# A change to a kernel

A Trainium2 kernel in raw Bass. Each change is traced through the code before it is run; then its result is given, and at the end why.

## The inputs

From the reference program:

~~~python
kernel_name = 'mk_flamingo_gated_d2_seqx_r4_2a418d'
~~~

The reference program's inputs, by name, type and shape:

~~~text
x: float32 [8, 100, 256]
ctx_768: float32 [8, 361, 192]
mask_BxS2_bk0: bool [8, 361]
g_xattn: float32 [2]
g_ffn: float32 [2]
L0_xattn_Wq: float32 [256, 512]
L0_xattn_Wk: float32 [192, 512]
L0_xattn_Wv: float32 [192, 512]
L0_xattn_Wo: float32 [512, 256]
L0_xattn_bo: float32 [256]
L0_ffn_wf: float32 [256, 256]
L0_ffn_uf: float32 [256, 256]
L0_ffn_bf: float32 [256]
L0_ffn_wi: float32 [256, 256]
L0_ffn_ui: float32 [256, 256]
L0_ffn_bi: float32 [256]
L0_ffn_wc: float32 [256, 256]
L0_ffn_uc: float32 [256, 256]
L0_ffn_bc: float32 [256]
L0_ffn_wo: float32 [256, 256]
L0_ffn_uo: float32 [256, 256]
L0_ffn_bo: float32 [256]
L0_ffn_in_c: float32 [256]
L1_xattn_ln_x_g: float32 [192]
L1_xattn_ln_x_b: float32 [192]
L1_xattn_ln_l_g: float32 [256]
L1_xattn_ln_l_b: float32 [256]
L1_xattn_qn_g: float32 [64]
L1_xattn_kn_g: float32 [64]
L1_xattn_Wq: float32 [256, 256]
L1_xattn_Wkv: float32 [512, 192]
L1_xattn_Wlkv: float32 [512, 256]
L1_xattn_Wo: float32 [256, 256]
L1_xattn_bo: float32 [256]
L1_ffn_router_w: float32 [32, 256]
L1_ffn_router_bias: float32 [32]
L1_ffn_gate_w: float32 [32, 128, 256]
L1_ffn_up_w: float32 [32, 128, 256]
L1_ffn_down_w: float32 [32, 256, 128]
L1_ffn_sgate_w: float32 [512, 256]
L1_ffn_sup_w: float32 [512, 256]
L1_ffn_sdown_w: float32 [256, 512]
~~~

## The kernel

This version passes the check below. Parts that the changes do not touch are left out, as marked.

~~~python
import concourse.bass as bass
from concourse import mybir
from contextlib import ExitStack
NB = 8
S = 100
D = 256
KD = D // 128
C = 192
CR = C - 128
L = 361
LT = 3
LP = LT * 128
LR = L - 2 * 128
H0 = 8
H1 = 4
DH = 64
I0 = H0 * DH
I1 = H1 * DH
NK1 = LP + S
NE = 32
NSH = 4
TOK = NB * S
HALF = TOK // 2
BIG = 1e30
class Jobs:
    def __init__(self, banks, seq):
        self.banks = banks
        self.at, self.kind, self.count, self.high = {}, {}, {}, {}
# ... lines 29 to 31 left out
        for n, (key, kind) in enumerate(seq):
# ... lines 33 to 40 left out
    def bank(self, key):
        return self.banks[self.at[key] % len(self.banks)]
    def done(self, key):
        return self.at[key] + 1
    def emptied(self, key):
        return self.count[key]
# ... lines 47 to 49 left out
def build(nc, x, ctx, ctx_t, mask, rows, gate_rows, cols, w0, wo0, wffn, wlat, wctx, wo1, wrt, wmoe, ident_in, sel_in, out):
    F = mybir.dt.float32
    R = mybir.dt.float32r
    BF = mybir.dt.bfloat16
# ... lines 54 to 56 left out
    LE = L + 1
    with ExitStack() as stack, ExitStack() as early, ExitStack() as mid, ExitStack() as late:
        def sb(name, shape, dt=F, where=stack):
            return where.enter_context(nc.sbuf_tensor(name, shape, dt))
        def sem(name):
# ... lines 62 to 73 stand in the diff
        unit = sb("unit", [128, 1])
        nhalf = sb("nhalf", [128, 16])
        X = sb("X", [S, NB, D])
        xnfull = sb("XN", [128, NB * D])
        XN = xnfull[0:S, :].rearrange("p (b n) -> p b n", b=NB)
        WH = sb("WH", [128, 8 * KD * D], R)
        WL = sb("WL", [128, 8 * KD * D], R)
        Wrt = sb("Wrt", [128, KD, NE])
        P = sb("P", [S, 3, 512])
        PTs = sb("PTs", [128, 2, 4 * S])
        osb = sb("osb", [S, 2, I0])
        oTh = sb("oTh", [128, 2, 4, S], R)
        oTl = sb("oTl", [128, 2, 4, S], R)
        bn = sb("bn", [S, 6])
        bnc = sb("bnc", [128, LT, 6])
        MV = sb("MV", [128, 4, NB, 2])
        RS = sb("RS", [128, 4, NB])
# ... lines 91 to 100 left out
        bob = sb("bob", [S, 3, D])
        lmax = sb("lmax", [S, NB])
        lsum = sb("lsum", [S, NB])
        lrec = sb("lrec", [S, NB])
        def halves(t, lo, hi, k):
            return t[:, lo:hi].rearrange("p (k n) -> p k n", k=k)
        WF = [t[:, :].rearrange("p (g k n) -> p g k n", g=8, k=KD) for t in (WH, WL)]
# ... lines 108 to 128 stand in the diff
        v1flat = V1[:, :, :, :].rearrange("p b t n -> p (b t n)")
        ctok = xnfull[:, 0:2 * LT * C].rearrange("p (s t n) -> p s t n", s=2, t=LT)
        cval = xnfull[:, 2 * LT * C:2 * LT * C + 2 * LP].rearrange("p (k n) -> p k n", k=2)
        cells = [sb(n, [128, KD, S], R, mid) for n in ("cellH", "cellL")]
        mask8 = sb("mask8", [1, NB, L], mybir.dt.uint8, mid)
# ... lines 134 to 144 left out
        after = mid
# ... lines 146 to 165 left out
        w3f = take(v1flat, NB * 3 * NE, S).rearrange("p (b i n) -> p b i n", b=NB, i=3)
        w3b = take(v1flat, NB * 3 * NE // 2, S).bitcast(BF).rearrange("p (b n) -> p b n", b=NB)
        wT3 = take(v1flat, TOK // 2, 96).bitcast(BF)
# ... lines 169 to 181 stand in the diff
                 "st1", "rs1", "xn1", "j2", "e2a", "e2v", "h2",
                 "gated", "sigd", "tand", "celld", "cell_hi", "cell_lo",
                 "cst", "crs", "cnd", "cvald", "cnh", "cnl", "ksqd", "kss", "knd", "wctx_split", "lat_hi", "lat_lo",
                 "st2", "rs2", "z2d", "zh", "zl", "j3", "e3a", "e3v", "h3", "qss", "qknd",
                 "st3", "rs3", "y4", "j4", "e4v", "lsub", "lexp", "w3r",
# ... lines 187 to 210 stand in the diff
            if t + 1 < NB:
                seq += [(("ct", t + 1, i), "dve") for i in range(LT)]
            if t > 0:
                seq += [(("kt", t - 1, i), "dve") for i in range(LT)]
        J2 = Jobs([bank[0], bank[1], bank[6], bank[7]], seq)
# ... lines 216 to 218 left out
        seq = []
# ... lines 220 to 225 left out
        HEADS0 = NB * H0
        SBANK = [bank[2], bank[3], bank[6]]
        block = stack.enter_context(nc.Block())
        @block.sync
        def _(sp):
            def load_ct(b):
                s = b % 2
                if b >= 2:
                    sp.wait_ge(ct_split, 2 * (b - 1))
                sp.dma_start(cT[:, s, :, :], ctx_t[:, b, :].rearrange("(k p) n -> p k n", p=128)).then_inc(ld_ct[s], 16)
            def load_ck(b):
                s = b % 2
# ... lines 238 to 263 stand in the diff
                load_ck(b)
            sp.wait_ge(j2, len(J2.left))
            sp.wait_ge(cell_lo, NB + 1)
            sp.dma_start(rawlat[:, 0:6 * D].rearrange("p (k n) -> p k n", k=KD), wlat.rearrange("(k p) n -> p k n", p=128)).then_inc(ld_lat, 16)
            sp.dma_start(rawlat[:, 6 * D:8 * D].rearrange("p (k n) -> p k n", k=KD), wo1.rearrange("(k p) n -> p k n", p=128)).then_inc(ld_lat, 16)
            sp.wait_ge(pvd, HEADS0 + NB * H1)
# ... lines 270 to 284 left out
        def _(pool):
            chain = [0]
            def own(ins):
                chain[0] += 1
                ins.then_inc(plink, 1)
                pool.wait_ge(plink, chain[0])
            def split(dst, src, done):
                own(pool.tensor_copy(dst[0], src))
# ... lines 293 to 349 stand in the diff
                power(rstdc[:, s, :], mvc[:, s, :, 1], LT).then_inc(crs, 1)
# ... lines 351 to 403 left out
        def _(pe):
            def empty(jobs, key, ev):
                before = jobs.before(key)
                if before:
                    pe.wait_ge(ev[before[0]], before[1])
            def emptied(jobs, key, ev):
                eng, n = jobs.emptied(key)
                pe.wait_ge(ev[eng], n)
# ... lines 412 to 414 left out
            def product(dst, w, v, start, stop, skip=False):
                pe.matmul(dst, w[0], v[0], start=start, stop=False, skip_group_check=skip)
                pe.matmul(dst, w[0], v[1], start=False, stop=False, skip_group_check=skip)
                return pe.matmul(dst, w[1], v[0], start=False, stop=stop, skip_group_check=skip)
# ... lines 419 to 438 left out
            def values(g, h, bt, vals, rows_):
# ... lines 440 to 447 left out
            def heads(n, g0, sc, pv, tiles):
# ... lines 449 to 454 left out
                pv(n - 1)
            def turn_rows(jobs, key, sem_out, src, n):
# ... lines 457 to 547 stand in the diff
                for i in range(LT):
                    key = ("ct", b, i)
# ... lines 550 to 552 left out
                    m.then_inc(j2, 1)
# ... lines 554 to 587 left out
            def gates_c(t):
                pe.wait_ge(cell_hi, t + 1)
                for low in range(2):
                    if low:
                        pe.wait_ge(cell_lo, t + 1)
                    for g in range(3):
                        for m in range(KD):
                            for k in range(KD):
# ... lines 596 to 599 left out
                                else:
                                    for half in w:
                                        pe.matmul(gate_out(t, g, m), half, cells[0][:, k, :], start=False, stop=False,
# ... lines 603 to 610 stand in the diff
                gates_c(t)
# ... lines 612 to 619 left out
            pe.wait_ge(e2v, J2.total["dve"])
# ... lines 621 to 627 stand in the diff
                    key = ("hx", b)
                    empty(J3, key, E3)
                    dst = J3.bank(key)[0:S, 0:D]
# ... lines 631 to 646 left out
                def sc(h):
                    o = 64 * (h % 2)
                    score(HEADS0 + r * H1 + h, qT1[o:o + 64, r, h // 2, :], kT1[o:o + 64, r, h // 2, :], NK1, maskb[0:1, r, :])
                def pv(h):
                    values(HEADS0 + r * H1 + h, h, NB + r, lambda i, k: V1[0:k, r, i, h * DH:(h + 1) * DH], [128, 128, 128, S])
# ... lines 652 to 760 left out
        def _(act):
            def job(sem_in, jobs, key):
# ... lines 763 to 769 stand in the diff
                if g >= 3:
                    act.wait_ge(ptd, g - 2)
                act.activation(P[:, g % 3, 0:nk], SBANK[g % 3][0:S, 0:nk], ACT.Exp, bias=nmax[:, g:g + 1],
                               accum_out=esum[:, g:g + 1]).then_inc(expd, 1)
            def turned(g, tiles):
                act.wait_ge(ptd, g + 1)
                if g >= 2:
                    act.wait_ge(pvd, g - 1)
                copy(PTs[:, g % 2, 0:tiles * S], bank[4 + g % 2][:, 0:tiles * S]).then_inc(pt_a, 1)
            def heads(n, g0, nk, tiles):
                for h in range(n):
                    if (g0 + h) % 2 == 0:
                        turned(g0 + h, tiles)
                    if h + 3 < n:
# ... lines 784 to 818 stand in the diff
                    act.wait_ge(j2, J2.done(("kv", b - 1, LT - 1)))
                copy(cnT[0][:, :, :], cval).then_inc(cnh, 1)
# ... lines 821 to 916 left out
        def _(dve):
            chain = [0]
            def own(ins):
                chain[0] += 1
                ins.then_inc(link, 1)
                dve.wait_ge(link, chain[0])
            def job(sem_in, jobs, key):
                dve.wait_ge(sem_in, jobs.done(key))
            def stats(src, p, b, done):
# ... lines 926 to 930 left out
                dve.tensor_scalar(mv[:, 1:2], mv[:, 1:2], 1e-5, None, ALU.add).then_inc(done, 1)
            def standardise(b, p):
                return dve.tensor_scalar(XN[:, b, :], X[:, b, :], MV[0:S, p, b, 0:1], RS[0:S, p, b:b + 1], ALU.subtract, ALU.mult)
            def low(jobs, key, hsem, dst, src, hi):
                dve.wait_ge(hsem, jobs.high[key])
# ... lines 936 to 960 stand in the diff
                dve.wait_ge(scored, g + 1)
                dve.tensor_reduce(nmax[:, g:g + 1], SBANK[g % 3][0:S, 0:nk], AX.X, ALU.max, negate=True).then_inc(maxed, 1)
            def turned(g, tiles):
                dve.wait_ge(ptd, g + 1)
                dve.wait_ge(pvd, g - 1) if g >= 2 else None
                dve.tensor_copy(PTs[:, g % 2, 0:tiles * S], bank[4 + g % 2][:, 0:tiles * S]).then_inc(pt_v, 1)
            def heads(n, g0, nk, tiles):
                for h in range(n):
                    if (g0 + h) % 2:
                        turned(g0 + h, tiles)
                    if h + 3 < n:
                        maximum(g0 + h + 3, nk)
            def normalise(bt, g0, n):
# ... lines 974 to 980 left out
            def output(jobs, j, h, e, b, gain, n):
                s = b % 2
                key = ("ot", b)
                src = chunks(jobs.bank(key)[:, 0:n * S], n)
                low(jobs, key, h, oTl[:, s, 0:n, :], src, oTh[:, s, 0:n, :]).then_inc(e, 1)
                key = ("wo", b)
                job(j, jobs, key)
# ... lines 988 to 1028 stand in the diff
                dve.tensor_copy(cells[0][:, :, :], cell[:, t % 2, :, :]).then_inc(cell_hi, 1)
                dve.wait_ge(cell_hi, t + 1)
                dve.tensor_tensor(cells[1][:, :, :], cell[:, t % 2, :, :], cells[0][:, :, :].bitcast(F), ALU.subtract).then_inc(cell_lo, 1)
# ... lines 1032 to 1071 left out
            def key_turn(b):
                for i in range(LT):
                    key = ("kt", b, i)
                    job(j2, J2, key)
                    dve.tensor_copy(kT1[:, b, :, i * 128:(i + 1) * 128], chunks(J2.bank(key)[:, 0:D], KD)).then_inc(e2v, 1)
            dve.wait_ge(j1, len(J1.left))
# ... lines 1078 to 1088 stand in the diff
            context_stats(1)
# ... lines 1090 to 1114 left out
            for r in ROUNDS:
# ... lines 1116 to 1162 left out
                if real(r + 2):
# ... lines 1164 to 1166 left out
                    dve.tensor_scalar(ssq[:, b, :], ssq[:, b, :], 1.0 / DH, 1e-16, ALU.mult, ALU.max).then_inc(qss, 1)
                if real(r):
                    heads(H1, HEADS0 + r * H1, NK1, 4)
                    normalise(NB + r, HEADS0 + r * H1, H1)
# ... lines 1171 to 1177 stand in the diff
            def router_2():
                dve.wait_ge(lexp, 1)
# ... lines 1180 to 1255 left out
    def chunks(w):
        return w.reshape(-1, KD, 128, 128).transpose(0, 2, 1, 3).reshape(-1, 128, D)
# ... lines 1258 to 1293 left out
~~~

## The check

Each version is built for the chip and then run in the instruction-level simulator with its race detector on. The run must end, and the outputs must be finite and agree with the reference within bounds. A version can fail by a data race, a semaphore race, a deadlock, NaN or inf, wrong values, a read of memory that it has not written, or a refusal by the build. The simulator fills memory that was never written with NaN and refuses most reads of bytes that still belong to an earlier tile.

## Change 1, to the kernel above

~~~diff
--- before.py
+++ after.py
@@ -62,12 +62,12 @@
             return stack.enter_context(nc.semaphore(name))
         ident = sb("ident", [128, 128])
         identb = sb("identb", [128, 128], BF)
-        ROWS = 4 + 3 * D + NE
+        ROWS = 4 + NE
         rowb = sb("rowb", [128, ROWS])
         GB = sb("GB", [2, 4 * D], R)
         ones2 = sb("ones2", [2, 128], R)
         onesb = sb("onesb", [1, 128], BF)
-        maskb = sb("maskb", [1, NB, NK1], BF)
+        maskb = sb("maskb", [2, NB, NK1], BF)
         colv = sb("colv", [128, 12])
         gains = sb("gains", [128, 4])
         qk_gain = sb("qk_gain", [128, 1])
@@ -108,21 +108,21 @@
         Wlat = [halves(t, 0, 6 * D, KD) for t in (WH, WL)]
         Wo1 = [halves(t, 6 * D, 8 * D, KD) for t in (WH, WL)]
         Wexp = [halves(t, 8 * D, 14 * D, 2) for t in (WH, WL)]
+        xTH = sb("xTH", [128, KD, TOK], R)
+        xTL = sb("xTL", [128, KD, TOK], R)
         W0 = [sb(n, [128, 4, KD, I0], R, early) for n in ("W0H", "W0L")]
         Wk0, Wv0, Wq0, Wo0 = ([t[:, i, :, :] for t in W0] for i in range(4))
         Wo0 = [t.rearrange("p k (a n) -> p (k a) n", n=D) for t in Wo0]
         kT0 = [sb(n, [128, 2, 4, LE], R, early) for n in ("kT0H", "kT0L")]
         v0 = sb("v0", [128, 2, LT, I0], F, early)
         cT = sb("cT", [128, 2, 2, LE], F, early)
-        cTs = [sb(n, [128, 2, LE], R, early) for n in ("cTH", "cTL")]
-        qT0 = [sb(n, [128, 2, 4, S], R, early) for n in ("qT0H", "qT0L")]
-        xnT0 = [sb(n, [128, 2, KD, S], R, early) for n in ("xnT0H", "xnT0L")]
-        raw = sb("raw", [128, 8 * KD * D], F, early)
-        GBraw = P[0:2, 1:3, :].rearrange("p a n -> p (a n)")
-        GBlow = osb[0:2, :, :].rearrange("p a n -> p (a n)")
+        cTs = [sb(n, [128, 2, 2, LE], R, early) for n in ("cTH", "cTL")]
+        qT0 = [sb(n, [128, 2, 4, 2 * S], R, early) for n in ("qT0H", "qT0L")]
+        xnT0 = [sb(n, [128, KD, 2 * S], R, early) for n in ("xnT0H", "xnT0L")]
+        raw = sb("raw", [128, 2, KD * I0], F, early)
+        rawq = xnfull[:, 4 * D:8 * D]
+        GBraw = maskb[:, :, :].rearrange("p b n -> p (b n)")[:, 0:8 * D].bitcast(F)
         early.close()
-        xTH = sb("xTH", [128, KD, TOK], R, mid)
-        xTL = sb("xTL", [128, KD, TOK], R, mid)
         kT1 = sb("kT1", [128, NB, KD, NK1], F, mid)
         V1 = sb("V1", [128, NB, LT + 1, I1], F, mid)
         k1flat = kT1[:, :, :, :].rearrange("p b k n -> p (b k n)")
@@ -169,13 +169,13 @@
         sel = take(v1flat, NE * 64, 96).bitcast(BF)
         mid.close()
         bank = [stack.enter_context(nc.psum_tensor(f"bank{i}", [128, 512], F)) for i in range(8)]
-        names = ["ld_x", "ld_small", "ld_wk", "ld_wv", "ld_wq", "ld_wo", "ld_wf", "ld_w1", "ld_lat", "ld_sel", "ld_mask",
+        names = ["ld_x", "ld_small", "ld_wk", "ld_wv", "ld_wq", "ld_wo", "ld_w1", "ld_lat", "ld_sel", "ld_mask",
                  "init",
                  "initv",
                  "link",
                  "plink",
                  "alink",
-                 "tanh_g", "wsplit0", "wo_split", "wf_split", "gb_split", "ct_split",
+                 "tanh_g", "whi", "wsplit0", "wo_split", "wf_split", "gb_split", "ct_split",
                  "st0", "rs0", "xn0",
                  "j1", "e1a", "e1v", "h1",
                  "scored", "maxed", "expd", "ptd", "pt_a", "pt_v", "pvd", "normed",
@@ -187,24 +187,29 @@
                  "g_ready", "u_ready", "wb_ready", "sild", "wbd", "swd", "prodd", "hhi", "hlo", "downd", "wes",
                  "oev", "oea", "jf", "fin", "stored"]
         sems = {n: sem(n) for n in names}
-        (ld_x, ld_small, ld_wk, ld_wv, ld_wq, ld_wo, ld_wf, ld_w1, ld_lat, ld_sel, ld_mask, init, initv, link, plink, alink,
-         tanh_g, wsplit0, wo_split, wf_split, gb_split, ct_split, st0, rs0, xn0, j1, e1a, e1v, h1, scored, maxed, expd, ptd,
+        (ld_x, ld_small, ld_wk, ld_wv, ld_wq, ld_wo, ld_w1, ld_lat, ld_sel, ld_mask, init, initv, link, plink, alink,
+         tanh_g, whi, wsplit0, wo_split, wf_split, gb_split, ct_split, st0, rs0, xn0, j1, e1a, e1v, h1, scored, maxed, expd, ptd,
          pt_a, pt_v, pvd, normed, st1, rs1, xn1, j2, e2a, e2v, h2, gated, sigd, tand, celld, cell_hi, cell_lo, cst, crs, cnd,
          cvald, cnh, cnl, ksqd, kss, knd, wctx_split, lat_hi, lat_lo, st2, rs2, z2d, zh, zl, j3, e3a, e3v, h3, qss, qknd,
          st3, rs3, y4, j4, e4v, lsub, lexp, w3r, g_ready, u_ready, wb_ready, sild, wbd, swd, prodd, hhi, hlo, downd, wes,
          oev, oea, jf, fin, stored) = (sems[n] for n in names)
         ld_ct = [sem("ld_ct0"), sem("ld_ct1")]
         ld_ck = [sem("ld_ck0"), sem("ld_ck1")]
+        ld_wf = [sem("ld_wf0"), sem("ld_wf1")]
         ld_we = [sem("ld_we0"), sem("ld_we1")]
-        seq = []
-        for b in range(NB + 1):
-            if b < NB:
-                seq += [(("k", b, c), "both") for c in range(4)] + [(("xt", b), "both"), (("v", b, 0), "act"), (("v", b, 1), "act"),
-                                                                    (("q", b), "both"), (("v", b, 2), "dve")]
-            if b > 0:
-                seq += [(("ot", b - 1), "both"), (("wo", b - 1), "dve")]
-        J1 = Jobs(bank[0:2], seq)
-        seq = [(("xt", b), "both") for b in range(NB)] + [(("ct", 0, i), "dve") for i in range(LT)]
+        def beside0(b, h):
+            n = b + 1
+            table = {0: [("x1", b - 2), ("xt", n)], 1: [("k", n, 0)], 2: [("q", n, 0), ("ot", b - 1)], 3: [("q", n, 1), ("k", n, 1)],
+                     4: [("k", n, 2), ("wo", b - 1)], 5: [("k", n, 3)], 6: [("v", n, 0), ("v", n, 1)], 7: [("v", n, 2)]}
+            return [key for key in table[h] if 0 <= key[1] < NB and (key[0] not in ("xt", "q") or key[1] % 2 == 0)]
+        BEFORE0 = [("xt", 0)] + [("k", 0, c) for c in range(4)] + [("q", 0, i) for i in range(2)] + [("v", 0, i) for i in range(LT)]
+        AFTER0 = [("x1", NB - 2), ("ot", NB - 1), ("wo", NB - 1), ("x1", NB - 1)]
+        def left_by(key):
+            if key[0] == "v":
+                return "dve" if key[2] == LT - 1 else "act"
+            return "dve" if key[0] == "wo" else "both"
+        J1 = Jobs(bank[0:2], [(key, left_by(key)) for key in BEFORE0 + [k for b in range(NB) for h in range(H0) for k in beside0(b, h)] + AFTER0])
+        seq = [(("ct", 0, i), "dve") for i in range(LT)]
         for t in range(NB + 1):
             if t < NB:
                 seq += [(("kv", t, i), "act") for i in range(LT)]
@@ -238,26 +243,36 @@
                 if b >= 2:
                     sp.wait_ge(j2, J2.done(("ct", b - 2, LT - 1)))
                 sp.dma_start(ctok[:, s, :, :], ctx[b, :, :].rearrange("(t p) c -> p t c", p=128)).then_inc(ld_ck[s], 16)
-            rawk = raw[:, :].rearrange("p (g k n) -> p g k n", g=4, k=KD)
+            def as_rows(w):
+                return w.rearrange("(k p) n -> p k n", p=128)
             load_ct(0)
             for g, s in ((0, ld_wk), (1, ld_wv)):
-                sp.dma_start(rawk[:, g, :, :], w0[g, :, :].rearrange("(k p) n -> p k n", p=128)).then_inc(s, 16)
-            sp.dma_start(X[:, :, :], x.rearrange("b s d -> s b d")).then_inc(ld_x, 16)
-            sp.dma_start(ident[:, :], ident_in).then_inc(ld_x, 16)
-            sp.dma_start(rawk[:, 2, :, :], w0[2, :, :].rearrange("(k p) n -> p k n", p=128)).then_inc(ld_wq, 16)
-            sp.dma_start(raw[:, 6 * I0:8 * I0].rearrange("p (k n) -> p k n", k=4), wo0.rearrange("(k p) n -> p k n", p=128)).then_inc(ld_wo, 16)
+                sp.dma_start(raw[:, g, :].rearrange("p (k n) -> p k n", k=KD), as_rows(w0[g, :, :])).then_inc(s, 16)
+                if g == 0:
+                    sp.dma_start(ident[:, :], ident_in).then_inc(ld_x, 16)
+                    sp.dma_start(X[:, :, :], x.rearrange("b s d -> s b d")).then_inc(ld_x, 16)
+                    sp.dma_start(rawq.rearrange("p (k n) -> p k n", k=KD), as_rows(w0[2, :, :])).then_inc(ld_wq, 16)
             load_ct(1)
-            sp.dma_start(Wrt[:, :, :], wrt.rearrange("(k p) n -> p k n", p=128)).then_inc(ld_w1, 16)
-            sp.wait_ge(wsplit0, 3)
-            sp.wait_ge(wo_split, 1)
-            sp.dma_start(raw[:, :].rearrange("p (g k n) -> p g k n", g=8, k=KD), wffn.rearrange("g (k p) n -> p g k n", p=128)).then_inc(ld_wf, 16)
-            for b in range(2, NB):
+            sp.wait_ge(wsplit0, 1)
+            sp.dma_start(raw[:, 0, :].rearrange("p (k n) -> p k n", k=4), as_rows(wo0)).then_inc(ld_wo, 16)
+            sp.dma_start(Wrt[:, :, :], as_rows(wrt)).then_inc(ld_w1, 16)
+            for i in range(4):
+                if i == 0:
+                    sp.wait_ge(wsplit0, 2)
+                elif i == 1:
+                    sp.wait_ge(wo_split, 1)
+                else:
+                    sp.wait_ge(wf_split, i - 1)
+                sp.dma_start(raw[:, (i + 1) % 2, :].rearrange("p (g k n) -> p g k n", g=2, k=KD),
+                             wffn[2 * i:2 * i + 2, :, :].rearrange("g (k p) n -> p g k n", p=128)).then_inc(ld_wf[(i + 1) % 2], 16)
+                if i + 2 < NB:
+                    load_ct(i + 2)
+            for b in range(6, NB):
                 load_ct(b)
             sp.wait_ge(j1, len(J1.left))
-            sp.wait_ge(wf_split, 8)
+            sp.wait_ge(wf_split, 4)
             sp.dma_start(ctxraw[:, :, :], wctx.rearrange("(k p) n -> p k n", p=128)).then_inc(ld_w1, 16)
             sp.dma_start(mask8[:, :, :], mask).then_inc(ld_mask, 16)
-            sp.wait_ge(j2, J2.done(("xt", NB - 1)))
             load_ck(0)
             load_ck(1)
             for b in range(2, NB):
@@ -293,57 +308,52 @@
                 pool.tensor_tensor(dst[1], src, dst[0].bitcast(F), ALU.subtract).then_inc(done, 1)
             def power(dst, src, width):
                 return pool.tensor_tensor(dst, src, nhalf[0:dst.shape[0], 0:width], ALU.pow)
-            pool.dma_start(rowb[:, :], rows.partition_broadcast(128)).then_inc(ld_small, 16)
+            pool.dma_start(rowb[:, 0:4], rows[0:4].partition_broadcast(128)).then_inc(ld_small, 16)
+            pool.dma_start(bob[:, :, :], rows[4:4 + 3 * D].partition_broadcast(S)).then_inc(ld_small, 16)
             pool.dma_start(colv[:, :], cols).then_inc(ld_small, 16)
             pool.dma_start(GBraw, gate_rows).then_inc(ld_small, 16)
+            pool.dma_start(rowb[:, 4:ROWS], rows[4 + 3 * D:4 + 3 * D + NE].partition_broadcast(128)).then_inc(ld_small, 16)
             pool.memset(nhalf[:, :], -0.5).then_inc(init, 1)
             pool.memset(unit[:, :], 1.0).then_inc(init, 1)
-            own(pool.memset(P[:, 0, :], 0.0))
-            pool.tensor_scalar(ones2[:, :], P[0:2, 0, 0:128], 1.0, None, ALU.add).then_inc(init, 2)
+            own(pool.memset(P[:, :, :], 0.0))
+            pool.tensor_scalar(ones2[:, :], P[0:2, 0, 0:128], 1.0, None, ALU.add).then_inc(init, 1)
             pool.memset(onesb[:, :], 1.0).then_inc(init, 1)
             def split_ct(b):
                 s = b % 2
                 pool.wait_ge(ld_ct[s], 16 * (b // 2 + 1))
-                if b:
-                    pool.wait_ge(j1, J1.done(("v", b - 1, 2)))
-                own(pool.tensor_copy(cTs[0][:, :, :], cT[:, s, :, :]))
-                pool.tensor_tensor(cTs[1][:, :, :], cT[:, s, :, :], cTs[0][:, :, :].bitcast(F), ALU.subtract).then_inc(ct_split, 2)
-            split_ct(0)
-            pool.wait_ge(init, 5)
-            pool.wait_ge(st0, 1)
-            power(RS[0:S, 0, 0:1], MV[0:S, 0, 0, 1:2], 1).then_inc(rs0, 1)
-            pool.wait_ge(ld_small, 48)
-            pool.wait_ge(ld_x, 32)
-            own(pool.tensor_copy(GB[:, :], GBraw))
-            own(pool.tensor_tensor(GBlow, GBraw, GB[:, :].bitcast(F), ALU.subtract))
-            own(pool.tensor_scalar(GBlow, GBlow, ident[0:2, 1:2], None, ALU.mult))
-            own(pool.tensor_scalar(GBraw, GB[:, :].bitcast(F), ident[0:2, 0:1], None, ALU.mult))
-            pool.tensor_tensor(GB[:, :], GBraw, GBlow, ALU.add).then_inc(gb_split, 1)
-            pool.wait_ge(gb_split, 1)
-            own(pool.memset(P[:, 1:3, :], 0.0))
-            pool.tensor_copy(lrec[0:1, 0:1], P[0:1, 1, 0:1]).then_inc(init, 1)
+                if b >= 2:
+                    pool.wait_ge(j1, J1.done(("v", b - 2, 2)))
+                own(pool.tensor_copy(cTs[0][:, s, :, :], cT[:, s, :, :]))
+                pool.tensor_tensor(cTs[1][:, s, :, :], cT[:, s, :, :], cTs[0][:, s, :, :].bitcast(F), ALU.subtract).then_inc(ct_split, 1)
+            pool.wait_ge(init, 4)
+            def power0(b):
+                pool.wait_ge(st0, b + 1)
+                power(RS[0:S, 0, b:b + 1], MV[0:S, 0, b, 1:2], 1).then_inc(rs0, 1)
+            power0(0)
+            power0(1)
+            split_ct(1)
             pool.wait_ge(ld_wo, 16)
-            split([Wo0[i].rearrange("p k n -> p (k n)") for i in range(2)], raw[:, 6 * I0:8 * I0], wo_split)
+            split([Wo0[i].rearrange("p k n -> p (k n)") for i in range(2)], raw[:, 0, :], wo_split)
             for b in range(NB):
-                if b + 1 < NB:
-                    pool.wait_ge(st0, b + 2)
-                    power(RS[0:S, 0, b + 1:b + 2], MV[0:S, 0, b + 1, 1:2], 1).then_inc(rs0, 1)
-                    split_ct(b + 1)
+                if b + 2 < NB:
+                    split_ct(b + 2)
+                    power0(b + 2)
                 if b:
                     pool.wait_ge(st1, b)
                     power(RS[0:S, 1, b - 1:b], MV[0:S, 1, b - 1, 1:2], 1).then_inc(rs1, 1)
-                if b == 0:
-                    pool.wait_ge(ld_wf, 16)
-                n = KD * D
-                split([WH[:, b * n:(b + 1) * n], WL[:, b * n:(b + 1) * n]], raw[:, b * n:(b + 1) * n], wf_split)
+                if b < 4:
+                    n = 2 * KD * D
+                    pool.wait_ge(ld_wf[(b + 1) % 2], 16 * (b // 2 + 1))
+                    split([WH[:, b * n:(b + 1) * n], WL[:, b * n:(b + 1) * n]], raw[:, (b + 1) % 2, :], wf_split)
             pool.wait_ge(st1, NB)
             power(RS[0:S, 1, NB - 1:NB], MV[0:S, 1, NB - 1, 1:2], 1).then_inc(rs1, 1)
             pool.wait_ge(ld_w1, 32)
             split([Wctx[i][:, :, :] for i in range(2)], ctxraw[:, :, :], wctx_split)
             pool.wait_ge(ld_mask, 16)
+            pool.wait_ge(gb_split, 1)
             own(pool.memset(maskb[:, :, 0:LP], -BIG))
             own(pool.memset(maskb[:, :, LP:NK1], 0.0))
-            pool.tensor_scalar(maskb[:, :, 0:L], mask8[:, :, :], BIG, -BIG, ALU.mult, ALU.add).then_inc(init, 1)
+            pool.tensor_scalar(maskb[0:1, :, 0:L], mask8[:, :, :], BIG, -BIG, ALU.mult, ALU.add).then_inc(init, 1)
             def context_scale(b):
                 s = b % 2
                 pool.wait_ge(cst, b + 1)
@@ -457,91 +467,93 @@
                 for k in range(n):
                     m = pe.transpose(jobs.bank(key)[:, k * S:(k + 1) * S], src[:, k * 128:(k + 1) * 128], ident[0:S, 0:S])
                 m.then_inc(sem_out, 1)
-            def project(b):
-                s = b % 2
-                pe.wait_ge(ct_split, 2 * (b + 1))
-                if b == 0:
-                    pe.wait_ge(wsplit0, 1)
-                for c in range(4):
-                    key = ("k", b, c)
-                    empty(J1, key, E1)
+            def beside(key):
+                name, b = key[0:2]
+                empty(J1, key, E1)
+                dst = J1.bank(key)
+                if name == "xt":
+                    pe.wait_ge(xn0, b + 2)
+                    for k in range(KD):
+                        for i in range(2):
+                            m = pe.transpose(dst[:, (k * 2 + i) * S:(k * 2 + i + 1) * S], XN[:, b + i, k * 128:(k + 1) * 128], ident[0:S, 0:S])
+                elif name == "x1":
+                    pe.wait_ge(xn1, b + 1)
+                    turn_rows(J1, key, j1, XN[:, b, :], KD)
+                elif name == "k":
+                    c = key[2]
+                    pe.wait_ge(ct_split, b + 1)
+                    if b == 0:
+                        pe.wait_ge(wsplit0, 1)
                     for k, r in ((0, 128), (1, CR)):
-                        m = product(J1.bank(key)[:, 0:LE], [w[0:r, k, c * 128:(c + 1) * 128] for w in Wk0],
-                                    [t[0:r, k, :] for t in cTs], k == 0, k == 1)
-                    m.then_inc(j1, 1)
-                key = ("xt", b)
-                pe.wait_ge(xn0, b + 1)
-                empty(J1, key, E1)
-                turn_rows(J1, key, j1, XN[:, b, :], KD)
-                def values_of(i):
-                    key = ("v", b, i)
+                        m = product(dst[:, 0:LE], [w[0:r, k, c * 128:(c + 1) * 128] for w in Wk0],
+                                    [t[0:r, b % 2, k, :] for t in cTs], k == 0, k == 1)
+                elif name == "v":
+                    i = key[2]
                     n = min(128, L - i * 128)
-                    if b == 0 and i == 0:
+                    if b == 0:
                         pe.wait_ge(wsplit0, 2)
-                    empty(J1, key, E1)
                     for k, r in ((0, 128), (1, CR)):
-                        m = product(J1.bank(key)[0:n, :], [t[0:r, k, i * 128:i * 128 + n] for t in cTs],
+                        m = product(dst[0:n, :], [t[0:r, b % 2, k, i * 128:i * 128 + n] for t in cTs],
                                     [w[0:r, k, :] for w in Wv0], k == 0, k == 1)
-                    m.then_inc(j1, 1)
-                values_of(0)
-                values_of(1)
-                key = ("q", b)
-                if b == 0:
-                    pe.wait_ge(wsplit0, 3)
-                emptied(J1, ("xt", b), E1)
-                empty(J1, key, E1)
-                for c in range(4):
-                    for k in range(KD):
-                        m = product(J1.bank(key)[:, c * S:(c + 1) * S], [w[:, k, c * 128:(c + 1) * 128] for w in Wq0],
-                                    [t[:, s, k, :] for t in xnT0], k == 0, k == KD - 1)
+                elif name == "q":
+                    if b == 0:
+                        pe.wait_ge(wsplit0, 3)
+                    emptied(J1, ("xt", b), E1)
+                    for i in range(2):
+                        c = key[2] * 2 + i
+                        for k in range(KD):
+                            m = product(dst[:, i * 2 * S:(i + 1) * 2 * S], [w[:, k, c * 128:(c + 1) * 128] for w in Wq0],
+                                        [t[:, k, :] for t in xnT0], k == 0, k == KD - 1)
+                elif name == "ot":
+                    pe.wait_ge(normed, b + 1)
+                    turn_rows(J1, key, j1, osb[:, b % 2, :], 4)
+                else:
+                    if b == 0:
+                        pe.wait_ge(wo_split, 1)
+                    emptied(J1, ("ot", b), E1)
+                    for c in range(4):
+                        m = product(dst[0:S, 0:D], [t[:, b % 2, c, :] for t in (oTh, oTl)], [w[:, c, :] for w in Wo0], c == 0, c == 3)
+                if name in ("x1", "ot"):
+                    return
                 m.then_inc(j1, 1)
-                values_of(2)
-            def output0(b):
-                s = b % 2
-                key = ("ot", b)
-                pe.wait_ge(normed, b + 1)
-                empty(J1, key, E1)
-                turn_rows(J1, key, j1, osb[:, s, :], 4)
-                emptied(J1, key, E1)
-                key = ("wo", b)
-                empty(J1, key, E1)
-                for c in range(4):
-                    m = product(J1.bank(key)[0:S, 0:D], [t[:, s, c, :] for t in (oTh, oTl)], [w[:, c, :] for w in Wo0], c == 0, c == 3)
-                m.then_inc(j1, 1)
+            def score0(g):
+                b, h = divmod(g, H0)
+                o = 64 * (h % 2)
+                if h == 0:
+                    emptied(J1, ("q", b - b % 2, 1), E1)
+                if h % 2 == 0:
+                    emptied(J1, ("k", b, h // 2), E1)
+                lo = b % 2 * S
+                score(g, [t[o:o + 64, b // 2 % 2, h // 2, lo:lo + S] for t in qT0], [t[o:o + 64, b % 2, h // 2, :] for t in kT0], LE, None)
+            def values0(g):
+                b, h = divmod(g, H0)
+                if h == 0:
+                    for i in range(LT):
+                        emptied(J1, ("v", b, i), E1)
+                values(g, h, b, lambda i, k: v0[0:k, b % 2, i, h * DH:(h + 1) * DH], [128, 128, LR])
             pe.wait_ge(ld_x, 32)
-            for b in range(NB):
-                s = b % 2
-                project(b)
-                def sc(h):
-                    o = 64 * (h % 2)
-                    score(b * H0 + h, [t[o:o + 64, s, h // 2, :] for t in qT0], [t[o:o + 64, s, h // 2, :] for t in kT0], LE, None)
-                def pv(h):
-                    if h == 0:
-                        for i in range(LT):
-                            emptied(J1, ("v", b, i), E1)
-                    values(b * H0 + h, h, b, lambda i, k: v0[0:k, s, i, h * DH:(h + 1) * DH], [128, 128, LR])
-                emptied(J1, ("q", b), E1)
-                for h in range(3):
-                    sc(h)
-                if b:
-                    if b == 1:
-                        pe.wait_ge(wo_split, 1)
-                    output0(b - 1)
-                if b == 0:
-                    pe.wait_ge(init, 6)
-                heads(H0, b * H0, sc, pv, LT)
-            output0(NB - 1)
-            pe.wait_ge(wf_split, 8)
+            for key in BEFORE0:
+                beside(key)
+            for g in range(3):
+                score0(g)
+            pe.wait_ge(init, 4)
+            for g in range(HEADS0):
+                turn(g, LT)
+                if g + 3 < HEADS0:
+                    score0(g + 3)
+                for key in beside0(g // H0, g % H0):
+                    beside(key)
+                if g:
+                    values0(g - 1)
+            values0(HEADS0 - 1)
+            for key in AFTER0:
+                beside(key)
+            pe.wait_ge(wf_split, 4)
             pe.wait_ge(gb_split, 1)
             pe.wait_ge(e1v, J1.total["dve"])
             pt_wait(HEADS0 - 2)
             pt_wait(HEADS0 - 1)
             pe.wait_ge(normed, NB)
-            for b in range(NB):
-                key = ("xt", b)
-                pe.wait_ge(xn1, b + 1)
-                empty(J2, key, E2)
-                turn_rows(J2, key, j2, XN[:, b, :], KD)
             def context_turn(b):
                 s = b % 2
                 pe.wait_ge(cnd, b + 1)
@@ -603,8 +615,6 @@
                                                   skip_group_check=True)
                         if low and g:
                             last.then_inc(gated, 1)
-            for b in range(NB):
-                emptied(J2, ("xt", b), E2)
             gates_x(0)
             context_turn(0)
             for t in range(NB):
@@ -621,7 +631,7 @@
             pe.wait_ge(e2a, J2.total["act"])
             pe.wait_ge(cell_lo, NB + 1)
             pe.wait_ge(tand, NB)
-            pe.wait_ge(init, 7)
+            pe.wait_ge(init, 5)
             def round1(r):
                 if real(r + 4):
                     b = r + 4
@@ -763,7 +773,17 @@
                 act.wait_ge(sem_in, jobs.done(key))
             def copy(dst, src, scale=1.0):
                 return act.activation(dst, src, ACT.Copy, scale=scale)
-            act.wait_ge(ld_small, 48)
+            def high(dst, src):
+                act.activation(dst, src, ACT.Copy).then_inc(whi, 1)
+            act.wait_ge(ld_ct[0], 16)
+            high(cTs[0][:, 0, :, :], cT[:, 0, :, :])
+            act.wait_ge(ld_wk, 16)
+            high(W0[0][:, 0, :, :], raw[:, 0, :].rearrange("p (k n) -> p k n", k=KD))
+            act.wait_ge(ld_wq, 16)
+            high(W0[0][:, 2, :, :], rawq.rearrange("p (k n) -> p k n", k=KD))
+            act.wait_ge(ld_wv, 16)
+            high(W0[0][:, 1, :, :], raw[:, 1, :].rearrange("p (k n) -> p k n", k=KD))
+            act.wait_ge(ld_small, 80)
             act.activation(gains[:, :], rowb[:, 0:4], ACT.Tanh).then_inc(tanh_g, 1)
             def exps(g, nk):
                 act.wait_ge(maxed, g + 1)
@@ -784,35 +804,45 @@
                         exps(g0 + h + 3, nk)
             def chunks(ap, k):
                 return ap.rearrange("p (k n) -> p k n", k=k)
-            act.wait_ge(init, 6)
-            for b in range(NB):
+            def beside(key):
+                name, b = key[0:2]
                 s = b % 2
-                if b >= 2:
-                    act.wait_ge(scored, H0 * (b - 1))
-                for c in range(4):
-                    job(j1, J1, ("k", b, c))
-                    copy(kT0[0][:, s, c, :], J1.bank(("k", b, c))[:, 0:LE]).then_inc(h1, 1)
-                job(j1, J1, ("xt", b))
-                copy(xnT0[0][:, s, :, :], chunks(J1.bank(("xt", b))[:, 0:KD * S], KD)).then_inc(h1, 1)
-                if b >= 2:
-                    act.wait_ge(pvd, H0 * (b - 1))
-                for i in range(2):
-                    job(j1, J1, ("v", b, i))
-                    copy(v0[:, s, i, :], J1.bank(("v", b, i))[:, :]).then_inc(e1a, 1)
-                job(j1, J1, ("q", b))
-                copy(qT0[0][:, s, :, :], chunks(J1.bank(("q", b))[:, 0:4 * S], 4), DH ** -0.5).then_inc(h1, 1)
-                for h in range(3):
-                    exps(b * H0 + h, L)
-                if b:
-                    job(j1, J1, ("ot", b - 1))
-                    copy(oTh[:, 1 - s, :, :], chunks(J1.bank(("ot", b - 1))[:, 0:4 * S], 4)).then_inc(h1, 1)
-                heads(H0, b * H0, L, LT)
-            job(j1, J1, ("ot", NB - 1))
-            copy(oTh[:, (NB - 1) % 2, :, :], chunks(J1.bank(("ot", NB - 1))[:, 0:4 * S], 4)).then_inc(h1, 1)
+                src = J1.bank(key)
+                if name == "wo" or key[0:1] + key[2:] == ("v", LT - 1):
+                    return
+                job(j1, J1, key)
+                if name == "xt":
+                    copy(xnT0[0][:, :, :], chunks(src[:, 0:4 * S], KD)).then_inc(h1, 1)
+                elif name == "x1":
+                    copy(xTH[:, :, b * S:(b + 1) * S], chunks(src[:, 0:KD * S], KD)).then_inc(h1, 1)
+                elif name == "k":
+                    if key[2] == 0 and b >= 2:
+                        act.wait_ge(scored, H0 * (b - 1))
+                    copy(kT0[0][:, s, key[2], :], src[:, 0:LE]).then_inc(h1, 1)
+                elif name == "v":
+                    if key[2] == 0 and b >= 2:
+                        act.wait_ge(pvd, H0 * (b - 1))
+                    copy(v0[:, s, key[2], :], src[:, :]).then_inc(e1a, 1)
+                elif name == "q":
+                    i = key[2] * 2
+                    copy(qT0[0][:, b // 2 % 2, i:i + 2, :], chunks(src[:, 0:4 * S], 2), DH ** -0.5).then_inc(h1, 1)
+                else:
+                    copy(oTh[:, s, :, :], chunks(src[:, 0:4 * S], 4)).then_inc(h1, 1)
+            for key in BEFORE0:
+                beside(key)
+            act.wait_ge(init, 4)
+            for g in range(3):
+                exps(g, L)
+            for g in range(HEADS0):
+                if g % 2 == 0:
+                    turned(g, LT)
+                if g + 3 < HEADS0:
+                    exps(g + 3, L)
+                for key in beside0(g // H0, g % H0):
+                    beside(key)
+            for key in AFTER0:
+                beside(key)
             act.wait_ge(j1, len(J1.left))
-            for b in range(NB):
-                job(j2, J2, ("xt", b))
-                copy(xTH[:, :, b * S:(b + 1) * S], chunks(J2.bank(("xt", b))[:, 0:KD * S], KD)).then_inc(h2, 1)
             def context_high(b):
                 act.wait_ge(cvald, b + 1)
                 if b:
@@ -936,25 +966,19 @@
                 return dve.tensor_tensor(dst, src, hi.bitcast(F), ALU.subtract)
             def chunks(ap, k):
                 return ap.rearrange("p (k n) -> p k n", k=k)
-            rawk = raw[:, :].rearrange("p (g k n) -> p g k n", g=4, k=KD)
-            for g, arrived in ((0, ld_wk), (1, ld_wv), (2, ld_wq)):
-                if g == 2:
-                    dve.wait_ge(ld_x, 32)
-                    stats(X[:, 0, :], 0, 0, st0)
-                dve.wait_ge(arrived, 16)
-                own(dve.tensor_copy(W0[0][:, g, :, :], rawk[:, g, :, :]))
-                dve.tensor_tensor(W0[1][:, g, :, :], rawk[:, g, :, :], W0[0][:, g, :, :].bitcast(F), ALU.subtract).then_inc(wsplit0, 1)
-            dve.tensor_copy(identb[:, :], ident[:, :]).then_inc(initv, 1)
-            dve.wait_ge(tanh_g, 1)
-            GATE = (0, 2, 1)
-            for i in range(3):
-                dve.tensor_scalar(bob[:, i, :], rowb[0:S, 4 + i * D:4 + (i + 1) * D], gains[0:S, GATE[i]:GATE[i] + 1], None,
-                                  ALU.mult).then_inc(initv, 1)
-            own(dve.tensor_scalar(qk_gain[:, :], colv[:, 8:9], colv[:, 9:10], DH ** -0.5, ALU.mult, ALU.mult))
-            dve.wait_ge(initv, 4)
-            def normalise_rows(b):
-                dve.wait_ge(rs0, b + 1)
-                standardise(b, 0).then_inc(xn0, 1)
+            def low_part(dst, src, hi, n, done):
+                dve.wait_ge(whi, n)
+                dve.tensor_tensor(dst, src, hi.bitcast(F), ALU.subtract).then_inc(done, 1)
+            low_part(cTs[1][:, 0, :, :], cT[:, 0, :, :], cTs[0][:, 0, :, :], 1, ct_split)
+            low_part(W0[1][:, 0, :, :], raw[:, 0, :].rearrange("p (k n) -> p k n", k=KD), W0[0][:, 0, :, :], 2, wsplit0)
+            dve.wait_ge(ld_x, 32)
+            stats(X[:, 0, :], 0, 0, st0)
+            stats(X[:, 1, :], 0, 1, st0)
+            dve.wait_ge(rs0, 1)
+            standardise(0, 0).then_inc(xn0, 1)
+            dve.wait_ge(rs0, 2)
+            standardise(1, 0).then_inc(xn0, 1)
+            def put_bias(b):
                 dve.wait_ge(xn0, b + 1)
                 own(dve.tensor_tensor(X[:, b, :], X[:, b, :], bob[:, 0, :], ALU.add))
             def maximum(g, nk):
@@ -988,41 +1012,92 @@
                 dve.scalar_tensor_tensor(out=X[:, b, :], in0=jobs.bank(key)[0:S, 0:D], scalar=gain, in1=X[:, b, :],
                                          op0=ALU.mult, op1=ALU.add).then_inc(e, 1)
                 dve.wait_ge(e, jobs.emptied(key)[1])
-            normalise_rows(0)
-            for b in range(NB):
+            def beside(key):
+                name, b = key[0:2]
                 s = b % 2
-                if b + 1 < NB:
-                    stats(X[:, b + 1, :], 0, b + 1, st0)
-                for c in range(4):
-                    key = ("k", b, c)
-                    low(J1, key, h1, kT0[1][:, s, c, :], J1.bank(key)[:, 0:LE], kT0[0][:, s, c, :]).then_inc(e1v, 1)
-                key = ("xt", b)
-                low(J1, key, h1, xnT0[1][:, s, :, :], chunks(J1.bank(key)[:, 0:KD * S], KD), xnT0[0][:, s, :, :]).then_inc(e1v, 1)
-                key = ("q", b)
-                dve.wait_ge(h1, J1.high[key])
-                dve.scalar_tensor_tensor(out=qT0[1][:, s, :, :].rearrange("p k n -> p (k n)"), in0=J1.bank(key)[:, 0:4 * S], scalar=DH ** -0.5,
-                                         in1=qT0[0][:, s, :, :].bitcast(F).rearrange("p k n -> p (k n)"),
-                                         op0=ALU.mult, op1=ALU.subtract).then_inc(e1v, 1)
-                key = ("v", b, 2)
-                job(j1, J1, key)
-                dve.tensor_copy(v0[0:LR, s, 2, :], J1.bank(key)[0:LR, :]).then_inc(e1v, 1)
-                for h in range(3):
-                    maximum(b * H0 + h, L)
-                if b:
-                    output(J1, j1, h1, e1v, b - 1, gains[0:S, 0:1], 4)
+                src = J1.bank(key)
+                if name == "xt":
+                    low(J1, key, h1, xnT0[1][:, :, :], chunks(src[:, 0:4 * S], KD), xnT0[0][:, :, :]).then_inc(e1v, 1)
+                elif name == "x1":
+                    low(J1, key, h1, xTL[:, :, b * S:(b + 1) * S], chunks(src[:, 0:KD * S], KD), xTH[:, :, b * S:(b + 1) * S]).then_inc(e1v, 1)
+                elif name == "k":
+                    c = key[2]
+                    low(J1, key, h1, kT0[1][:, s, c, :], src[:, 0:LE], kT0[0][:, s, c, :]).then_inc(e1v, 1)
+                elif name == "v":
+                    if key[2] == LT - 1:
+                        job(j1, J1, key)
+                        dve.tensor_copy(v0[0:LR, s, 2, :], src[0:LR, :]).then_inc(e1v, 1)
+                elif name == "q":
+                    i = key[2] * 2
+                    dve.wait_ge(h1, J1.high[key])
+                    dve.scalar_tensor_tensor(out=qT0[1][:, b // 2 % 2, i:i + 2, :].rearrange("p k n -> p (k n)"), in0=src[:, 0:4 * S],
+                                             scalar=DH ** -0.5, in1=qT0[0][:, b // 2 % 2, i:i + 2, :].bitcast(F).rearrange("p k n -> p (k n)"),
+                                             op0=ALU.mult, op1=ALU.subtract).then_inc(e1v, 1)
+                elif name == "ot":
+                    low(J1, key, h1, oTl[:, s, :, :], chunks(src[:, 0:4 * S], 4), oTh[:, s, :, :]).then_inc(e1v, 1)
+                else:
+                    job(j1, J1, key)
+                    dve.scalar_tensor_tensor(out=X[:, b, :], in0=src[0:S, 0:D], scalar=gains[0:S, 0:1], in1=X[:, b, :],
+                                             op0=ALU.mult, op1=ALU.add).then_inc(e1v, 1)
+                    dve.wait_ge(e1v, J1.emptied(key)[1])
+            def put_gate_biases():
+                own(dve.tensor_copy(GB[:, :], GBraw))
+                own(dve.tensor_tensor(GBraw, GBraw, GB[:, :].bitcast(F), ALU.subtract))
+                own(dve.tensor_scalar(GB[:, :], GB[:, :].bitcast(F), ident[0:2, 0:1], None, ALU.mult))
+                dve.scalar_tensor_tensor(out=GB[:, :], in0=GBraw, scalar=ident[0:2, 1:2], in1=GB[:, :].bitcast(F),
+                                         op0=ALU.mult, op1=ALU.add).then_inc(gb_split, 1)
+            for key in BEFORE0:
+                if key == ("q", 0, 0):
+                    low_part(W0[1][:, 2, :, :], rawq.rearrange("p (k n) -> p k n", k=KD), W0[0][:, 2, :, :], 3, wsplit0)
+                if key == ("v", 0, 2):
+                    pass
+                if key == ("k", 0, 1):
+                    low_part(W0[1][:, 1, :, :], raw[:, 1, :].rearrange("p (k n) -> p k n", k=KD), W0[0][:, 1, :, :], 4, wsplit0)
+                beside(key)
+            for g in range(3):
+                maximum(g, L)
+            for g in range(HEADS0):
+                b, h = divmod(g, H0)
+                if g % 2:
+                    turned(g, LT)
+                if g + 3 < HEADS0:
+                    maximum(g + 3, L)
+                if b == 0 and h == 0:
+                    dve.wait_ge(tanh_g, 1)
+                    GATE = (0, 2, 1)
+                    for i in range(3):
+                        dve.tensor_scalar(bob[:, i, :], bob[:, i, :], gains[0:S, GATE[i]:GATE[i] + 1], None, ALU.mult).then_inc(initv, 1)
+                    dve.tensor_copy(identb[:, :], ident[:, :]).then_inc(initv, 1)
+                    own(dve.tensor_scalar(qk_gain[:, :], colv[:, 8:9], colv[:, 9:10], DH ** -0.5, ALU.mult, ALU.mult))
+                    dve.wait_ge(initv, 4)
+                if b == 0 and h in (3, 4):
+                    put_bias(h - 3)
+                if b == 1 and h == 0:
+                    put_gate_biases()
+                if h == 1 and b:
+                    normalise(b - 1, (b - 1) * H0, H0)
+                for key in beside0(b, h):
+                    beside(key)
+                if h == 3 and b + 2 < NB:
+                    stats(X[:, b + 2, :], 0, b + 2, st0)
+                if h == 5 and b:
                     stats(X[:, b - 1, :], 1, b - 1, st1)
-                heads(H0, b * H0, L, LT)
-                normalise(b, b * H0, H0)
-                if b + 1 < NB:
-                    normalise_rows(b + 1)
-                if b:
+                if h == 6 and b + 2 < NB:
+                    dve.wait_ge(rs0, b + 3)
+                    if b + 2 == 4:
+                        dve.wait_ge(wsplit0, 3)
+                    standardise(b + 2, 0).then_inc(xn0, 1)
+                    put_bias(b + 2)
+                if h == 7 and b:
                     dve.wait_ge(rs1, b)
                     standardise(b - 1, 1).then_inc(xn1, 1)
-            b = NB - 1
-            output(J1, j1, h1, e1v, b, gains[0:S, 0:1], 4)
-            stats(X[:, b, :], 1, b, st1)
-            dve.wait_ge(rs1, NB)
-            standardise(b, 1).then_inc(xn1, 1)
+            normalise(NB - 1, (NB - 1) * H0, H0)
+            for key in AFTER0:
+                if key == ("x1", NB - 1):
+                    stats(X[:, NB - 1, :], 1, NB - 1, st1)
+                    dve.wait_ge(rs1, NB)
+                    standardise(NB - 1, 1).then_inc(xn1, 1)
+                beside(key)
             def cell_parts(t):
                 if t:
                     dve.wait_ge(gated, 2 * t)
@@ -1078,11 +1153,6 @@
             for k in range(KD):
                 own(dve.tensor_copy(cell[:, 0, k, :], colv[:, 10 + k:11 + k].broadcast_to([128, S])))
             cell_parts(0)
-            for b in range(NB):
-                key = ("xt", b)
-                low(J2, key, h2, xTL[:, :, b * S:(b + 1) * S], chunks(J2.bank(key)[:, 0:KD * S], KD),
-                    xTH[:, :, b * S:(b + 1) * S]).then_inc(e2v, 1)
-            dve.wait_ge(j2, J2.done(("xt", NB - 1)))
             own(dve.memset(cval[:, 1, :], 0.0))
             context_stats(0)
             context_norm(0)
@@ -1171,7 +1241,7 @@
             def router_1():
                 dve.wait_ge(j4, 1)
                 own(dve.tensor_tensor(logit, bank[2][0:S, 0:NB * NE].rearrange("p (b n) -> p b n", b=NB),
-                                      rowb[0:S, 4 + 3 * D:ROWS].unsqueeze(1).broadcast_to([S, NB, NE]), ALU.add))
+                                      rowb[0:S, 4:ROWS].unsqueeze(1).broadcast_to([S, NB, NE]), ALU.add))
                 own(dve.memset(prob[:, :, NE:NE + 8], -1.0))
                 own(dve.tensor_reduce(lmax[:, :], logit, AX.X, ALU.max))
                 dve.tensor_tensor(logit, logit, lmax[:, :].unsqueeze(2).broadcast_to([S, NB, NE]), ALU.subtract).then_inc(lsub, 1)
~~~

### Trace

**Step 1. The hunks, in order.**
- 62: `ROWS` shrinks to 36; `maskb` gets two partitions.
- 108: `xTH`/`xTL` move to the outer stack; `cTs` gets two slots; `qT0` and `xnT0` hold batch pairs; `raw` becomes two slots of 1024 floats; `rawq` lies in `xnfull`; `GBraw` lies in `maskb`.
- 169 and 187: `whi` is added, `ld_wf` becomes a pair, and job list J1 is rebuilt from `BEFORE0`, `beside0`, `AFTER0`. J2 loses `xt`.
- 238 (SP): the weight load order changes, `load_ct(2..5)` goes inside the wffn loop, and 6 and 7 follow.
- 293 (Pool): five small loads; `split_ct` now increments `ct_split` by 1; a new order of `power0` and splits.
- 457, 603, 621 (PE): `beside`, `score0`, `values0`; waits on `ct_split` become `b + 1`; `init` becomes 4 and 5.
- 763 and 784 (ACT): `high` copies, `beside`.
- 936, 988, 1078 (DVE): `low_part`, `beside`, gate biases, new stats placement.
- 1171: the router bias index follows `ROWS`.

**Step 2. Small shapes and views.** `raw[:, 0, :]` holds KD*I0 = 1024 floats; wo is 4*256 = 1024 and a wffn pair is 2*2*256 = 1024. `rawq` is columns 1024 to 2047 of `xnfull`, also 1024. `GBraw` takes 2048 bf16 out of 8*484 = 3872 and reads them as 1024 floats = 4D. These agree.

**Step 3. Is `rawq` overwritten too soon?** XN rows 4 to 7 share its bytes. The first such write is `standardise(4, 0)`, behind `dve.wait_ge(wsplit0, 3)`. The third increment is the Wq `low_part`, which itself waits `whi` 3, the ACT read of `rawq`. Closed by that guard.

**Step 4. Order of the `wsplit0` counts.** The low parts come as Wk (1), then Wv at key `("k", 0, 1)` (2), then Wq at `("q", 0, 0)` (3). PE waits 1 for k, 3 for q and 2 for v. The numbers match the order on the DVE.

**Step 5. The two `raw` slots.** wo into slot 0 waits `wsplit0` 1. wffn i=0 goes to slot 1 after `wsplit0` 2; i=1 to slot 0 after `wo_split` 1; i=2 to slot 1 after `wf_split` 1; i=3 to slot 0 after `wf_split` 2. Pool takes b=0 from slot 1 (`ld_wf[1]` 16), b=1 from slot 0 (16), b=2 from slot 1 (32), b=3 from slot 0 (32). The slots alternate correctly.

**Step 6. `init` and `ld_small`.** nhalf, unit, ones2 and onesb give 4, and the mask gives 5; the printed waits are 4 and 5. Five DMAs give 80, and ACT waits 80. Both close on the printed lines.

**Step 7. The context loads: who counts `ct_split`, and in what units?** The old split ended with `.then_inc(ct_split, 2)` and PE waited `2 * (b + 1)`. Now batch 0 is counted by `low_part(cTs[1][:, 0, :, :], ..., 1, ct_split)`, which adds 1, and batches 1 to 7 by `.then_inc(ct_split, 1)`. PE now waits `b + 1`. The whole run can reach only 8.

The third user of this count is in `load_ct`:
`if b >= 2: sp.wait_ge(ct_split, 2 * (b - 1))`.
That line stands in the kernel text between the hunk ending at old line 210 and the one starting at old line 238, and no hunk touches it. It still counts in twos. Do the remaining trips tolerate that?

- `load_ct(0)`, `load_ct(1)`: no wait. `ld_ct[0]` = 16, `ld_ct[1]` = 16.
- Batch 0 low part on DVE: `ct_split` = 1. `split_ct(1)` on Pool waits `ld_ct[1]` 16: `ct_split` = 2.
- SP, i=0: after `wsplit0` 2 it issues wffn 0, then `load_ct(2)` waits `ct_split` >= 2. That is met; `ld_ct[0]` becomes 32.
- Pool, b=0: `split_ct(2)` waits `ld_ct[0]` >= 16*(2//2+1) = 32 and `J1.done(("v", 0, 2))`, which PE reaches in `BEFORE0`. `ct_split` = 3.
- SP, i=1: after `wo_split` 1 it issues wffn 1, then `load_ct(3)` waits `ct_split` >= 2*(3-1) = 4.
- Pool, b=1: `split_ct(3)` waits `ld_ct[1]` >= 16*(3//2+1) = 32. That needs the DMA of `load_ct(3)`.

SP waits for the fourth split, and the fourth split waits for the load which SP has not issued. No other printed line increments `ct_split`; the old PE waits `2 * (b + 1)`, from increments of two by `split_ct` alone, match there being no other source. The cycle is SP to Pool and back, and it does not depend on timing.

**Step 8. Does anything else release it?** Only SP issues `ctx_t` loads. Pool cannot pass `split_ct(3)` in its stream, since its queue is in order. PE goes on to `("k", 3, 0)`, listed in `beside0(2, 1)`, whose `pe.wait_ge(ct_split, b + 1)` asks for 4 and stops as well. The last trip, `load_ct(7)`, would ask for 12 against a possible total of 8, so the wait is unreachable in any case.

**Step 9. Could a fault come earlier?** `ct_split` has two incrementers, DVE and Pool. Can Pool's first increment satisfy PE's wait for 1? `split_ct(1)` stands after `power0(1)`, which waits `st0` 2, and both stats follow the batch 0 low part on the strict FIFO DVE queue. That order closes it so far as the printed lines show.

The double slot of `cTs` is guarded by `J1.done(("v", b - 2, 2))`, after k and v of that batch on PE. The `cT` slot of batch 2 is reloaded only after `ct_split` 2, which follows both splits.

**Step 10. Space, in bytes.** Early scope: W0 32768, kT0 23168, v0 12288, cT 5792, cTs 11584, qT0 12800, xnT0 3200, raw 8192, sum 109792. The printed outer tensors come to roughly 99300 with `xTH` and `xTL` at 12800. About 209100 stands against about 208 KiB usable, by the Trainium skill's page on SBUF (224 KiB less 16 KiB of DMA scratch). Lines 91 to 100 are left out, so the total cannot be formed; a refusal for space stays possible but unshown.

Another open point is `bob[:, :, :]` as destination of a flat broadcast of 768 values: element counts agree at 768 per partition, and how the builder treats the differing ranks is not printed.

**Step 11. Weighing.** The certain fault is the count mismatch at `load_ct(3)`: SP asks for 4 where only 3 can be reached before its own load. Possible build refusals rest on unseen lines and rank below. The forecast is a run that stops with SP, Pool and then PE, ACT and DVE waiting on each other.

Verdict before the run: it deadlocks (chance of passing: 3 in 100).

### Result

The version deadlocked.

~~~text
DeadlockException: Deadlock detected!
simulate(): machine quiescent with 27 timeline(s) still parked — deadlock:
  Core 0: SP waits for PL, PL waits for SP.
  The program has branches, so an instruction said to be still to come may never run.
  Core 0: SP is stuck at I-69 (DMACopy, kernel.py:240): ct_split (Sem121) is 3 and must be >= 4. PL I-197 (TensorTensor, kernel.py:327) would add 1, but comes 2 instructions after I-194, where PL is stuck; 4 more in
~~~

## Trying a fix

Step 7 found it: at kernel.py:240 `load_ct(3)` wants `ct_split` 4 and holds 3; Pool's I-197 waits for that load. The count must be `b - 1`. Separately, PE wants `xn0` 4 at `("xt", 2)`, before DVE standardises batch 3; normalisation must run one batch further ahead.

~~~diff
--- before.py
+++ after.py
@@ -237,5 +237,5 @@
                 s = b % 2
                 if b >= 2:
-                    sp.wait_ge(ct_split, 2 * (b - 1))
+                    sp.wait_ge(ct_split, b - 1)
                 sp.dma_start(cT[:, s, :, :], ctx_t[:, b, :].rearrange("(k p) n -> p k n", p=128)).then_inc(ld_ct[s], 16)
             def load_ck(b):
@@ -332,4 +332,5 @@
             power0(0)
             power0(1)
+            power0(2)
             split_ct(1)
             pool.wait_ge(ld_wo, 16)
@@ -338,5 +339,6 @@
                 if b + 2 < NB:
                     split_ct(b + 2)
-                    power0(b + 2)
+                    if b + 3 < NB:
+                        power0(b + 3)
                 if b:
                     pool.wait_ge(st1, b)
@@ -975,8 +977,11 @@
             stats(X[:, 0, :], 0, 0, st0)
             stats(X[:, 1, :], 0, 1, st0)
+            stats(X[:, 2, :], 0, 2, st0)
             dve.wait_ge(rs0, 1)
             standardise(0, 0).then_inc(xn0, 1)
             dve.wait_ge(rs0, 2)
             standardise(1, 0).then_inc(xn0, 1)
+            dve.wait_ge(rs0, 3)
+            standardise(2, 0).then_inc(xn0, 1)
             def put_bias(b):
                 dve.wait_ge(xn0, b + 1)
@@ -1071,5 +1076,5 @@
                     own(dve.tensor_scalar(qk_gain[:, :], colv[:, 8:9], colv[:, 9:10], DH ** -0.5, ALU.mult, ALU.mult))
                     dve.wait_ge(initv, 4)
-                if b == 0 and h in (3, 4):
+                if b == 0 and h in (3, 4, 5):
                     put_bias(h - 3)
                 if b == 1 and h == 0:
@@ -1079,14 +1084,14 @@
                 for key in beside0(b, h):
                     beside(key)
-                if h == 3 and b + 2 < NB:
-                    stats(X[:, b + 2, :], 0, b + 2, st0)
+                if h == 3 and b + 3 < NB:
+                    stats(X[:, b + 3, :], 0, b + 3, st0)
                 if h == 5 and b:
                     stats(X[:, b - 1, :], 1, b - 1, st1)
-                if h == 6 and b + 2 < NB:
-                    dve.wait_ge(rs0, b + 3)
-                    if b + 2 == 4:
+                if h == 6 and b + 3 < NB:
+                    dve.wait_ge(rs0, b + 4)
+                    if b + 3 == 4:
                         dve.wait_ge(wsplit0, 3)
-                    standardise(b + 2, 0).then_inc(xn0, 1)
-                    put_bias(b + 2)
+                    standardise(b + 3, 0).then_inc(xn0, 1)
+                    put_bias(b + 3)
                 if h == 7 and b:
                     dve.wait_ge(rs1, b)
~~~

`load_ct(3)` now asks for 2 and `load_ct(7)` for 6, each counting exactly the splits of the slot's earlier batches. `xn0` reaches 3 before the heads, 4 in batch 0 and 6 in batch 2, ahead of each `xt` pair. Pool's `power0(b + 3)` follows a split whose values are already scheduled. No space is added. The main risk is another race or value fault in code the deadlock kept from running. Chance of passing: 70 in 100.

The patched version passed the check.

The run confirms the two mends together; neither was run alone, nor was the patched version run on a chip. It cures both cycles, and gives up having batch 2 normalised beside the heads. "must run one batch further ahead" is too strong: batch 3 could also be standardised at b=1, h=0, before `beside`. "exactly the splits of the slot's earlier batches" is false: 2 counts batches 0 and 1, and only 1 used that slot. Pool is stuck at I-194, not I-197.

## Why change 1 failed

A wait must count in the unit in which its semaphore is incremented. Before the change `.then_inc(ct_split, 2)` matched `2 * (b - 1)`. Batches 0 to b - 2 now give `b - 1`, and batch b - 2 is the last that used the slot.

The second cycle, which the printed message does not name and which is read from the code, has its own rule: a consumer of a pair must not stand, in its producer's own stream, ahead of what makes the pair. DVE's `beside(("xt", 2))` at b=1, h=0 needs PE's transpose, which needs batch 3, yet `standardise(3, 0)` came at b=1, h=6. The same held for batches 5 and 7. Before, `project(b)` transposed one batch, and its wait on `xn0` needed only `normalise_rows(b)`, which DVE issued before its own part of that batch.

A chip would hang too: the Trainium skill's page on debugging hangs names unsatisfiable semaphore waits as a cause. No chip run is shown.

The trace in hindsight. The forecast of a deadlock was right, and step 7 decided it: its counts are those of the code. Step 8 is false where it says "PE goes on to `("k", 3, 0)`": by the printed code PE stops earlier, at g = 8, on `("xt", 2)` with `pe.wait_ge(xn0, b + 2)`, needing 4 where only batches 0, 1 and 2 were standardised, so 3. The trace thus missed the second cycle, which the patched version does not have. The build completed, which settles step 10's doubts about space and about the `bob` broadcast being refused.

To carry over. When a change alters how much a semaphore is incremented, or how work is grouped in pairs, recheck every wait on it, in unchanged lines too, and check that the whole pair is produced before its consumer's place in the same engine's stream.
